# A change to a kernel

A Trainium2 kernel in raw Bass. Each change is traced through the code before it is run; then its result is given, and at the end why.

## The inputs

From the reference program:

~~~python
kernel_name = 'mk_adj_preln_d1_adj_r2_001c57'
_drawn_inputs = setup_inputs
def setup_inputs(seed: int=0):
    np.random.seed(seed)
    _w = jnp.asarray
    def _rec_inputs():
        import jax
        import jax.numpy as jnp
        _gk = jax.random.key(seed)
        x = 7.22e-05 + 1 * jax.random.normal(jax.random.fold_in(_gk, 1), (32, 256, 1024), jnp.float32)
        _a = jax.random.bernoulli(jax.random.fold_in(_gk, 2), 0.03125, (256, 256))
        _a = jnp.logical_or(_a, jnp.swapaxes(_a, -1, -2))
        _a = jnp.logical_or(_a, jnp.eye(256, dtype=bool))
        _af = _a.astype(jnp.float32)
        _af = _af * jax.random.uniform(jax.random.fold_in(_gk, 3), (256, 256), jnp.float32, 0.05, 0.0885215)
        adj = _af
        return (x, adj)
    x, adj = _rec_inputs()
    def _L0_gnn_setup():
        import jax, jax.numpy as jnp
        import numpy as np
        B, S, N = (8, 256, 1024)
        HID = 256
        K = 8
        def _construct_adj(x, k):
            Bn, Sn, Nn = x.shape
            fv = x.mean(axis=1)
            nf = fv / jnp.linalg.norm(fv, axis=1, keepdims=True)
            sim = nf[:, :, None] * nf[:, None, :]
            kk = min(k, Nn - 1)
            _, idx = jax.lax.top_k(sim, kk + 1)
            idx = idx[..., 1:]
            b_ix = jnp.arange(Bn)[:, None, None]
            r_ix = jnp.arange(Nn)[None, :, None]
            adj = jnp.zeros((Bn, Nn, Nn), x.dtype).at[b_ix, r_ix, idx].set(1.0)
            adj = jnp.maximum(adj, jnp.swapaxes(adj, 1, 2))
            d = jnp.arange(Nn)
            adj = adj.at[:, d, d].set(1.0)
            return adj
        def _gc(x, adj, W, b):
            deg = adj.sum(axis=2, keepdims=True)
            deg = jnp.where(deg == 0, jnp.ones_like(deg), deg)
            h = x @ W.T + b
            return jnp.einsum('bij,bjh->bih', adj / deg, h)
        key = jax.random.key(seed)
        k0, k1, k2 = jax.random.split(key, 3)
        x = jax.random.normal(k0, (B, S, N), jnp.float32)
        W1 = jax.random.normal(k1, (HID, S), jnp.float32) * 0.02
        b1 = jnp.zeros((HID,), jnp.float32)
        W2 = jax.random.normal(k2, (S, HID), jnp.float32) * 0.02
        b2 = jnp.zeros((S,), jnp.float32)
        return {'x': x, 'W1': W1, 'b1': b1, 'W2': W2, 'b2': b2}
    _L0_gnn_all = _L0_gnn_setup()
    _L0_gnn_in = {k: v for k, v in _L0_gnn_all.items() if k in ('b1', 'b2')}
    del _L0_gnn_all
    return {'x': x, 'adj': adj, 'L0_gnn_b1': _L0_gnn_in['b1'], 'L0_gnn_b2': _L0_gnn_in['b2']}
def setup_inputs(seed=0):
    import zlib
    import numpy as np
    out = dict(_drawn_inputs(seed))
    spreads = {'L0_gnn_b1': (0.0, 0.341), 'L0_gnn_b2': (0.0, 0.1)}
    factors = {}
    for name, (base, spread) in spreads.items():
        noise = np.random.default_rng([zlib.crc32(name.encode()), seed]).standard_normal(out[name].shape)
        drawn = base * np.exp(spread * noise) if base else spread * noise
        out[name] = jnp.asarray(drawn.astype(out[name].dtype))
    for name, factor in factors.items():
        out[name] = (out[name] * factor).astype(out[name].dtype)
    return out
~~~

## The kernel

This version passes the check below. Parts that the changes do not touch are left out, as marked.

~~~python
from contextlib import ExitStack
import numpy as np
import concourse.bass as bass
from concourse import mybir
F32 = mybir.dt.float32
F32R = mybir.dt.float32r
BF16 = mybir.dt.bfloat16
U32 = mybir.dt.uint32
ALU = mybir.AluOpType
ACT = mybir.ActivationFunctionType
AX_X = mybir.AxisListType.X
P = 128
KF = 2
S = KF * P
N = 1024
H = 512
G = 4
NX = 4
NR = 3
NH = 8
LEAD = 8
RB = 8
K_TOP = 8
NCLS = 8
NSRC = 9
T_MARK = -1e-30
M_MARK = -4.0
PAST = -5.0
BIG = -(2.0 ** 120)
C_COMMON, C_STATIC = 4, 6
D0 = float(K_TOP + 1)
# ... lines 32 to 37 left out
COLS = {}
def constants(n_groups):
# ... lines 40 to 46 left out
    parts = [
# ... lines 48 to 50 left out
        ("adj", np.tile(adj.reshape(1, -1), (P, 1))),
        ("keep_own", np.tile(keep_own.reshape(1, -1), (P, 1))),
        ("own", np.tile(own[None], (P, 1))),
        ("adj_common", np.tile(adj[None, :, C_COMMON] * D0, (P, 1))),
        ("adj_static", np.tile(adj[None, :, C_STATIC], (P, 1))),
# ... lines 56 to 68 left out
    mask = np.where(hidden[:, None], BIG, 0.0) * np.ones((1, P))
    return small, mask.astype(np.float32)
def build(nc, x, x_t, w_t, b1, b2, small, staged, out):
    NB = x.shape[0]
    LAST = NB - 1
    GROUPS = NB // G
    S_WID = small.shape[1]
    with ExitStack() as ctx:
        def sb(name, shape, dt=F32):
            return ctx.enter_context(nc.sbuf_tensor(name, shape, dt))
        def pb(name, shape, dt=F32):
            return ctx.enter_context(nc.psum_tensor(name, shape, dt))
        def sem(name):
            return ctx.enter_context(nc.semaphore(name))
        xin = sb("xin", [P, NX, KF, N])
# ... lines 84 to 88 left out
        r_hi = sb("r_hi", [P, KF, N], F32R)
# ... lines 90 to 92 left out
        code_r = sb("code_r", [P, N], BF16)
        onehot = sb("onehot", [P, 2, 2, N], F32R)
# ... lines 95 to 98 left out
        mask = sb("mask", [P, P], F32R)
        bias1 = sb("bias1", [P, KF])
        bias2 = sb("bias2", [P, KF])
        stats = sb("stats", [P, KF, 2, 6])
# ... lines 103 to 109 left out
        dst = sb("dst", [P, G])
# ... lines 111 to 116 left out
        cnt = sb("cnt", [P, 1])
        cnt_d = sb("cnt_d", [P, G * NCLS])
        mix = sb("mix", [P, 2, G, NCLS, NSRC])
        rdeg = sb("rdeg", [P, 2, G, NCLS])
        rdeg2 = sb("rdeg2", [P, 2, G])
        src1 = sb("src1", [P, KF, G, NCLS])
        src2 = sb("src2", [P, KF, 2 * G, NSRC])
        beta = sb("beta", [P, 2, KF, G, 2])
# ... lines 125 to 127 left out
        tab = sb("tab", [P, P], F32R)
# ... lines 129 to 131 left out
        XT = aux[:, H:H + S].rearrange("p (k q e) -> p k q e", k=KF, q=G)
        X1 = aux[:, H + S:H + S + KF * G * NCLS].rearrange("p (m g c) -> p m g c", m=KF, g=G)
        at = H + S + KF * G * NCLS
        DEG = aux[:, at:at + G * NCLS].rearrange("p (g c) -> p g c", g=G)
        RDS = aux[:, at + 32:at + 32 + G]
        SUMS = aux[:, at + 40:at + 40 + KF * G * 3].rearrange("p (k s g) -> p k s g", k=KF, s=3)
        PICK = aux[:, at + 64:at + 64 + K_TOP]
        NBC = aux[:, 2 * H - G * NCLS:2 * H]
        def c_(name):
            a, b = COLS[name]
            return cst[:, a:b]
        def rows_of(b, m):
            a = 32 * (b % 2) + 64 * m
            return slice(a, a + 2 * NCLS)
        def onehot_of(b, q, n):
            return onehot[q, (b // G) % 2, (b % G) // 2, n]
        def half_of(h):
            return slice(h * H, h * H + H)
        x_loaded = [sem(f"x_loaded{i}") for i in range(NX)]
        res_loaded = [sem(f"res_loaded{i}") for i in range(NR)]
        stored = [sem(f"stored{i}") for i in range(NR)]
        small_loaded = sem("small_loaded")
# ... lines 154 to 159 left out
        stats_ready = sem("stats_ready")
        std_ready = sem("std_ready")
        norm_ready = sem("norm_ready")
        h_ready = sem("h_ready")
        fv_done = sem("fv_done")
        fv_copied = sem("fv_copied")
        zero_ready = sem("zero_ready")
        code_ready = sem("code_ready")
        counted = sem("counted")
# ... lines 169 to 172 left out
        cntd_ready = sem("cntd_ready")
        cnt_done = sem("cnt_done")
        deg_ready = sem("deg_ready")
        mix_ready = sem("mix_ready")
        src1_ready = sem("src1_ready")
        x1_done = sem("x1_done")
        beta_ready = sem("beta_ready")
# ... lines 180 to 182 left out
        unit_ready = sem("unit_ready")
        l1_done = sem("l1_done")
        r_ready = sem("r_ready")
        rhi_ready = sem("rhi_ready")
        rlo_ready = sem("rlo_ready")
        prod_ready = sem("prod_ready")
        src3_ready = sem("src3_ready")
# ... lines 190 to 194 left out
        dve_stats = sem("dve_stats")
# ... lines 196 to 203 left out
        def group_at(t, step):
            k = (t + 1) // G + 1
            return k if (t + 1) % G == step and 1 < k < GROUPS else None
        def nth(b, h):
            return 2 * b + h + 1
        def pair1(b, h):
            i = h if b == 0 else 2 - (4 * b - 1 + 2 * h) % 3
            return ps[2 * i:2 * i + 2]
        def pair2(b, h):
            i = 2 - (4 * b + 2 + 2 * h) % 3
            return ps[2 * i:2 * i + 2]
        @block.sync
        def _(sp):
            x_v = x.rearrange("b (k p) n -> b p k n", p=P)
            out_v = out.rearrange("b (k p) n -> b p k n", p=P)
            def load_x(b):
                if b >= NX:
                    sp.wait_ge(h_ready, b - NX + 1)
                sp.dma_start(xin[:, b % NX], x_v[b]).then_inc(x_loaded[b % NX], 16)
            def load_res(b):
                if b >= NR:
                    sp.wait_ge(stored[b % NR], 16 * (b // NR))
                sp.dma_start(res[:, b % NR], x_v[b]).then_inc(res_loaded[b % NR], 16)
            load_x(0)
            sp.dma_start(cst[:], small).then_inc(small_loaded, 16)
            load_x(1)
            sp.dma_start(w[:], w_t.rearrange("(k p) n -> p k n", p=P)).then_inc(w_loaded, 16)
# ... lines 231 to 257 left out
        def _(act):
            def root(b):
                act.wait_ge(stats_ready, b + 1)
                nc.scalar.activation(std[:], mv[:, :, 1], ACT.Sqrt, bias=c_("eps")).then_inc(std_ready, 1)
            def normalise(b, kf):
                a, e = b % NH, b % RB
                if kf == 0:
                    act.wait_ge(norm_ready, b + 1)
                    if b >= NH:
                        act.wait_ge(hlo_ready, nth(b - NH, 1))
                last = nc.scalar.activation(
                    hb[:, a, kf], xin[:, b % NX, kf], ACT.Relu, bias=nmean[:, kf, e:e + 1],
                    scale=rstd[:, kf, e:e + 1], accum_out=h_tot[:, kf, e:e + 1])
                if kf == KF - 1:
                    last.then_inc(h_ready, 1)
            def take_sums(k):
                act.wait_ge(fv_done, k + 1)
                if k > 0:
                    act.wait_ge(code_ready, 2 * k)
                nc.scalar.activation(fv[:, 1:N], aux[:, 0:N - 1], ACT.Copy).then_inc(fv_copied, 1)
                nc.scalar.activation(fv[:, 0:1], aux[:, N - 1:N], ACT.Copy).then_inc(fv_copied, 1)
            def split_h(b, h):
                n = half_of(h)
                act.wait_ge(h_ready, b + 1)
                if b > 0:
                    act.wait_ge(h_used, nth(b - 1, h))
                nc.scalar.activation(h_hi[:, :, n], hb[:, b % NH, :, n], ACT.Copy).then_inc(hhi_ready, 1)
            def relu(b, h):
                k, g, e = b // G, b % G, b % RB
                gp = k % 2
                bank = pair1(b, h)
                if h == 0:
                    act.wait_ge(beta_ready, k + 1)
                if b > 0:
                    act.wait_ge(rlo_ready, nth(b - 1, h))
                for m in range(KF):
                    act.wait_ge(l1_done, 2 * nth(b, h) - 1 + m)
                    com = dict(bias=beta[:, gp, m, g, 0:1], scale=1.0 / (D0 * D0))
                    if h == 0:
                        nc.scalar.activation(r[:, m, K_TOP:H], bank[m][:, K_TOP:H], ACT.Relu,
                                             accum_out=src2[:, m, e, C_COMMON:C_COMMON + 1], **com)
                        last = nc.scalar.activation(
                            r[:, m, 0:K_TOP], bank[m][:, 0:K_TOP], ACT.Relu, bias=beta[:, gp, m, g, 1:2],
                            scale=rdeg2[:, gp, g:g + 1], accum_out=src2[:, m, e, C_STATIC:C_STATIC + 1])
                    else:
                        last = nc.scalar.activation(r[:, m, H:N], bank[m][:], ACT.Relu,
                                                    accum_out=src2[:, m, e, NCLS:NSRC], **com)
                    last.then_inc(r_ready, 1)
            def split_r(b, h):
                n = half_of(h)
                act.wait_ge(r_ready, 2 * nth(b, h))
                if b > 0:
                    act.wait_ge(l2_done, 2 * nth(b - 1, h))
                nc.scalar.activation(r_hi[:, :, n], r[:, :, n], ACT.Copy).then_inc(rhi_ready, 1)
# ... lines 312 to 329 left out
            split_h(1, 1)
            normalise(5, 0)
            normalise(5, 1)
            relu(0, 0)
            split_r(0, 0)
            root(6)
            relu(0, 1)
            split_r(0, 1)
            normalise(6, 0)
            root(7)
            normalise(6, 1)
            normalise(7, 0)
            normalise(7, 1)
            for t in range(LAST):
                if 0 < t < NB - LEAD:
                    normalise(t + LEAD, 0)
                    normalise(t + LEAD, 1)
                relu(t + 1, 0)
                split_r(t + 1, 0)
                if group_at(t, 0) is not None:
                    take_sums(group_at(t, 0))
                if t + 2 < NB:
                    split_h(t + 2, 0)
                relu(t + 1, 1)
                split_r(t + 1, 1)
                if t == 0:
                    take_sums(1)
                if t + 2 < NB:
                    split_h(t + 2, 1)
                if t == 0:
                    root(LEAD)
                    normalise(LEAD, 0)
                    normalise(LEAD, 1)
                if t + LEAD + 1 < NB:
                    root(t + LEAD + 1)
        @block.gpsimd
        def _(pool):
            def split_h(b, h):
                n = half_of(h)
                pool.wait_ge(hhi_ready, nth(b, h))
                for kf in range(KF):
                    last = nc.gpsimd.tensor_tensor(h_lo[:, kf, n], hb[:, b % NH, kf, n], h_hi[:, kf, n].bitcast(F32),
                                                   ALU.subtract)
                last.then_inc(hlo_ready, 1)
            def split_r(b, h):
                n = half_of(h)
                pool.wait_ge(rhi_ready, nth(b, h))
                for kf in range(KF):
                    last = nc.gpsimd.tensor_tensor(r_lo[:, kf, n], r[:, kf, n], r_hi[:, kf, n].bitcast(F32),
                                                   ALU.subtract)
                last.then_inc(rlo_ready, 1)
            def gather(k):
                pool.wait_ge(rows_ready, k + 1)
                if k > 0:
                    pool.wait_ge(xt_done, k)
                nc.gpsimd.indirect_dma_start(
                    out=xg[:], out_offset=None, in_=x_t,
                    in_offset=bass.IndirectOffsetOnAxis(ap=rows[:, 0:1], axis=0)).then_inc(gathered, 16)
            def tables(k):
                gp = k % 2
                mx = mix[:, gp, :, :, 0:NCLS]
                shape = [P, G, NCLS, NCLS]
                pool.wait_ge(deg_ready, k + 1)
                nc.gpsimd.tensor_tensor(
                    mx[:, :, :, C_STATIC], c_("adj_static").unsqueeze(1).broadcast_to([P, G, NCLS]),
                    dst[:].unsqueeze(2).broadcast_to([P, G, NCLS]),
                    ALU.mult).then_inc(pool_group, 1)
# ... lines 397 to 411 left out
            split_h(0, 0)
            split_h(0, 1)
            split_h(1, 0)
            split_h(1, 1)
            gather(0)
            tables(0)
            def products(b):
                e, gp, g = b % RB, (b // G) % 2, b % G
# ... lines 420 to 442 left out
        def _(pe):
            def first_sums():
                for q in range(G):
                    pe.wait_ge(h_ready, q + 1)
                    for h in range(2):
                        for kf in range(KF):
                            last = nc.tensor.matmul(
                                aux[32 * q:32 * q + 32, half_of(h)], c_("ones")[:, 0:32], hb[:, q, kf, half_of(h)],
                                start=(kf == 0), stop=(kf == KF - 1), tile_position=(0, 32 * q))
                last.then_inc(fv_done, 1)
# ... lines 453 to 479 left out
                                                src1[:, kf].rearrange("p g c -> p (g c)"),
                                                start=(kf == 0), stop=(kf == KF - 1), skip_group_check=True)
                last.then_inc(x1_done, 1)
            def product_hi(bank, mov, n):
                for m in range(KF):
                    for kf in range(KF):
                        for wt in (w_hi, w_lo):
                            nc.tensor.matmul(bank[m][:], wt[:, kf, m * P:m * P + P], mov[:, kf, n],
                                             start=(kf == 0 and wt is w_hi), stop=False, skip_group_check=True)
            def product_lo(bank, mov, n):
                for m in range(KF):
                    for kf in range(KF):
                        last = nc.tensor.matmul(bank[m][:], w_hi[:, kf, m * P:m * P + P], mov[:, kf, n],
                                                start=False, stop=False, skip_group_check=True)
                return last
# ... lines 495 to 507 left out
            def masks(b, h):
                pe.wait_ge(onehot_ready, b // G + 1)
                for m in range(KF):
                    q = rows_of(b, m)
                    nc.tensor.matmul(pair1(b, h)[m][:], mask[q, :], onehot_of(b, q, half_of(h)), start=False, stop=True,
                                     tile_position=(q.start, 0), skip_group_check=True).then_inc(l1_done, 1)
            def add_terms(b, h):
                pe.wait_ge(tab_ready, b + 1)
                for m in range(KF):
                    q = rows_of(b, m)
                    nc.tensor.matmul(pair2(b, h)[m][:], tab[q, :], onehot_of(b, q, half_of(h)), start=False, stop=True,
                                     tile_position=(q.start, 0), skip_group_check=True).then_inc(l2_done, 1)
            def layer2(b, h):
                n = half_of(h)
                bank = pair2(b, h)
                pe.wait_ge(rhi_ready, nth(b, h))
                product_hi(bank, r_hi, n)
                pe.wait_ge(rlo_ready, nth(b, h))
                product_lo(bank, r_lo, n)
            def class_terms(b):
                pe.wait_ge(src3_ready, b + 1)
                k = min(b // G + 1, GROUPS - 1) if b > 0 else 0
                pe.wait_ge(fv_copied, 2 * k + 2)
                for kf in range(KF):
                    for m in range(KF):
                        q = rows_of(b, m)
                        last = nc.tensor.matmul(
                            V2[q], src3[:, kf], w[:, kf, m * P:m * P + P],
                            start=(kf == 0), stop=(kf == KF - 1), tile_position=(0, q.start), skip_group_check=True)
                last.then_inc(v2_done, 1)
# ... lines 538 to 575 left out
                    column_sums(1)
                layer2(t + 1, 0)
            class_terms(LAST)
            layer2(LAST, 1)
            add_terms(LAST, 0)
            add_terms(LAST, 1)
        @block.vector
        def _(dve):
            def moments(b):
                a = b % NX
                dve.wait_ge(x_loaded[a], 16 * (b // NX + 1))
                for kf in range(KF):
                    for h in range(2):
                        last = nc.vector.bn_stats(stats[:, kf, h], xin[:, a, kf, half_of(h)])
                last.then_inc(dve_stats, 1)
                dve.wait_ge(dve_stats, b + 1)
                for kf in range(KF):
                    last = nc.vector.bn_aggr(mv[:, kf], stats[:, kf].rearrange("p a b -> p (a b)"))
                last.then_inc(stats_ready, 1)
            def scales(b):
                e = b % RB
                dve.wait_ge(std_ready, b + 1)
                nc.vector.reciprocal(rstd[:, :, e], std[:]).then_inc(dve_rstd, 1)
                dve.wait_ge(dve_rstd, b + 1)
                for kf in range(KF):
                    last = nc.vector.tensor_scalar(nmean[:, kf, e:e + 1], rstd[:, kf, e:e + 1], mv[:, kf, 0:1], -1.0,
                                                   ALU.mult, ALU.mult)
                last.then_inc(norm_ready, 1)
            def top_first(k):
                nc.vector.memset(fv[:, N:], PAST)
                dve.wait_ge(fv_copied, 2 * k + 2)
                nc.vector.max(best[:], fv[:, 0:N]).then_inc(dve_top, 1)
                nc.vector.tensor_scalar(code[:], fv[:, 0:N], 0.0, 4.0, ALU.is_equal, ALU.add).then_inc(zero_ready, 1)
            def top_next(k):
                dve.wait_ge(dve_top, 5 * k + 1)
                nc.vector.tensor_copy(first[:, 0:1], best[:, 0:1]).then_inc(dve_top, 1)
                dve.wait_ge(dve_top, 5 * k + 2)
                nc.vector.match_replace(fv[:], first[:], fv[:], T_MARK).then_inc(dve_top, 1)
                dve.wait_ge(dve_top, 5 * k + 3)
                nc.vector.max(best[:], fv[:, 0:N]).then_inc(dve_top, 1)
            def top_rows(k):
                dve.wait_ge(dve_top, 5 * k + 4)
                nc.vector.max_index(found[:], best[:], fv[:, 0:N]).then_inc(dve_pick, 1)
                dve.wait_ge(dve_pick, 4 * k + 1)
                nc.vector.tensor_copy(PICK, found[:]).then_inc(dve_pick, 1)
                dve.wait_ge(dve_pick, 4 * k + 2)
                nc.vector.tensor_tensor(picked[:], PICK, c_("pick_k"), ALU.mult).then_inc(dve_pick, 1)
                dve.wait_ge(dve_pick, 4 * k + 3)
                nc.vector.tensor_reduce(node[:], picked[:], AX_X, ALU.add).then_inc(dve_pick, 1)
                if k > 0:
                    dve.wait_ge(gathered, 16 * k)
                dve.wait_ge(dve_pick, 4 * k + 4)
                nc.vector.tensor_scalar(rows[:], node[:], c_("base")[:, k:k + 1], None, ALU.add).then_inc(rows_ready, 1)
            def top_mark(k):
                nc.vector.match_replace(fv[:, 0:N], best[:], fv[:, 0:N], M_MARK).then_inc(dve_top, 1)
            def codes(k):
                dve.wait_ge(zero_ready, 2 * k + 1)
                nc.vector.tensor_scalar(code[:, 1:K_TOP + 1], code[:, 1:K_TOP + 1], 2.0, None,
                                        ALU.add).then_inc(zero_ready, 1)
                dve.wait_ge(zero_ready, 2 * k + 2)
                dve.wait_ge(dve_top, 5 * k + 5)
                nc.vector.scalar_tensor_tensor(code_r[:, 0:N - 1], fv[:, 1:N], 0.0, code[:, 1:N], ALU.min,
                                               ALU.add).then_inc(code_ready, 1)
                nc.vector.scalar_tensor_tensor(code_r[:, N - 1:N], fv[:, 0:1], 0.0, code[:, 0:1], ALU.min,
                                               ALU.add).then_inc(code_ready, 1)
            def group_onehot(k, i):
                q = slice(64 * i, 64 * i + 64)
                dve.wait_ge(code_ready, 2 * k + 2)
                nc.vector.tensor_scalar(onehot[q, k % 2, i], code_r[q], c_("cls")[q], None, ALU.is_equal, ALU.add,
                                        accum_out=cnt[q]).then_inc(counted, 1)
            def group_counts(k):
                dve.wait_ge(counted, 2 * k + 2)
                nc.vector.tensor_scalar(cnt_d[:], c_("pick_n"), cnt[:], None, ALU.mult).then_inc(cntd_ready, 1)
            def group_twin(k, i):
                q = slice(64 * i, 64 * i + 64)
                o = slice(64 - 64 * i, 128 - 64 * i)
                last = nc.vector.tensor_scalar(onehot[o, k % 2, i], code_r[q], c_("cls")[q], None, ALU.is_equal)
                if i == 1:
                    last.then_inc(onehot_ready, 1)
            def group_degrees(k):
# ... lines 656 to 668 left out
                nc.vector.tensor_tensor(DEG, DEG, c_("own").unsqueeze(1).broadcast_to([P, G, NCLS]),
                                        ALU.add).then_inc(dve_deg, 1)
                dve.wait_ge(dve_deg, 4 * k + 3)
                nc.vector.reciprocal(RDS, DEG[:, :, C_STATIC]).then_inc(dve_deg, 1)
                nc.vector.tensor_copy(dst[:], DEG[:, :, C_STATIC])
                nc.vector.reciprocal(rdeg[:, gp], DEG).then_inc(deg_ready, 1)
                dve.wait_ge(dve_deg, 4 * k + 4)
                dve.wait_ge(deg_ready, k + 1)
                nc.vector.tensor_tensor(rdeg2[:, gp], RDS, rdeg[:, gp, :, C_STATIC], ALU.mult)
            def group_gathered(k):
                e = slice(G * (k % 2), G * (k % 2) + G)
                shape = [P, KF, G, 16]
                hg = XT[:, :, :, 0:16]
                dve.wait_ge(xt_done, k + 1)
                nc.vector.tensor_tensor(hg, hg, rstd[:, :, e].unsqueeze(3).broadcast_to(shape),
                                        ALU.mult).then_inc(dve_gnorm, 1)
                dve.wait_ge(dve_gnorm, 4 * k + 1)
                nc.vector.tensor_tensor(hg, hg, nmean[:, :, e].unsqueeze(3).broadcast_to(shape),
                                        ALU.add).then_inc(dve_gnorm, 1)
                dve.wait_ge(dve_gnorm, 4 * k + 2)
                nc.vector.tensor_scalar(hg, hg, 0.0, None, ALU.max).then_inc(dve_gnorm, 1)
                dve.wait_ge(dve_gnorm, 4 * k + 3)
                for s in range(2):
                    last = nc.vector.tensor_reduce(SUMS[:, :, 1 + s], hg[:, :, :, 8 * s:8 * s + 8], AX_X, ALU.add)
                last.then_inc(dve_gnorm, 1)
            def group_sources(k):
                gp = k % 2
                dve.wait_ge(dve_gnorm, 4 * k + 4)
                for c, s in ((slice(0, 4), 0), (slice(4, 8, 2), 1), (slice(5, 8, 2), 2)):
                    n = len(range(*c.indices(NCLS)))
                    last = nc.vector.tensor_tensor(
                        src1[:, :, :, c], rdeg[:, gp, :, c].unsqueeze(1).broadcast_to([P, KF, G, n]),
                        SUMS[:, :, s].unsqueeze(3).broadcast_to([P, KF, G, n]), ALU.mult)
                last.then_inc(src1_ready, 1)
            def group_biases(k):
                gp = k % 2
                e = slice(G * gp, G * gp + G)
                dve.wait_ge(x1_done, k + 1)
                if k == 0:
                    dve.wait_ge(bias_loaded, 32)
                nc.vector.tensor_tensor(
                    X1.rearrange("p m g c -> p m (g c)"), X1.rearrange("p m g c -> p m (g c)"),
                    bias1[:].unsqueeze(2).broadcast_to([P, KF, G * NCLS]), ALU.add).then_inc(dve_pre, 1)
                dve.wait_ge(dve_pre, k + 1)
                nc.vector.tensor_scalar(src2[:, :, e, 0:NCLS], X1, 0.0, None, ALU.max)
                nc.vector.tensor_tensor(
                    beta[:, gp], X1[:, :, :, C_COMMON:NCLS:2],
                    rdeg[:, gp, :, C_COMMON:NCLS:2].unsqueeze(1).broadcast_to([P, KF, G, 2]),
                    ALU.mult).then_inc(beta_ready, 1)
            def class_terms(b):
                dve.wait_ge(prod_ready, b + 1)
                nc.vector.tensor_reduce(
                    src3[:].rearrange("p k (d c) -> p k d c", d=2),
                    prod[:].unsqueeze(2).broadcast_to([P, KF, 2, NCLS, NSRC]), AX_X, ALU.add).then_inc(src3_ready, 1)
# ... lines 723 to 728 left out
            def finish(b, h):
                n = half_of(h)
                bank = pair2(b, h)
                if h == 0:
                    dve.wait_ge(res_loaded[b % NR], 16 * (b // NR + 1))
                for m in range(KF):
                    dve.wait_ge(l2_done, 2 * nth(b, h) - 1 + m)
                    nc.vector.scalar_tensor_tensor(res[:, b % NR, m, n], bank[m][:], bias2[:, m:m + 1],
                                                   res[:, b % NR, m, n], ALU.add, ALU.add).then_inc(out_ready, 1)
# ... lines 738 to 747 left out
            moments(5)
            top_first(0)
            top_next(0)
            top_rows(0)
            scales(5)
            top_mark(0)
            codes(0)
            group_onehot(0, 0)
            group_onehot(0, 1)
            group_counts(0)
            group_twin(0, 0)
            group_twin(0, 1)
            group_degrees(0)
            group_gathered(0)
            group_sources(0)
            moments(6)
            group_biases(0)
            scales(6)
            moments(7)
            class_terms(0)
            scales(7)
            for t in range(NB):
                if t > 0 and (t + 1) % G == 0 and (t + 1) // G < GROUPS:
                    group_biases((t + 1) // G)
                table(t)
                finish(t, 0)
                ahead = t + LEAD + 1 if t > 0 else LEAD
                if group_at(t, 1) is not None:
                    codes(group_at(t, 1))
                if group_at(t, 2) is not None:
                    group_counts(group_at(t, 2))
                if t == 2:
                    group_counts(1)
                if ahead < NB:
                    moments(ahead)
                if group_at(t, 0) is not None:
                    top_first(group_at(t, 0))
                    top_next(group_at(t, 0))
                if t == 1:
                    top_rows(1)
                    top_mark(1)
                    codes(1)
                if group_at(t, 2) is not None:
                    group_twin(group_at(t, 2), 0)
                if t == 2:
                    group_degrees(1)
                if group_at(t, 3) is not None:
                    group_degrees(group_at(t, 3))
                finish(t, 1)
                if group_at(t, 0) is not None:
                    top_rows(group_at(t, 0))
                if group_at(t, 1) is not None:
                    group_onehot(group_at(t, 1), 0)
                if t == 1:
                    group_onehot(1, 0)
                    group_onehot(1, 1)
                if group_at(t, 2) is not None:
                    group_twin(group_at(t, 2), 1)
                if group_at(t, 3) is not None:
                    group_sources(group_at(t, 3))
                if t + 1 < NB:
                    class_terms(t + 1)
                if group_at(t, 0) is not None:
                    top_mark(group_at(t, 0))
                if group_at(t, 1) is not None:
                    group_onehot(group_at(t, 1), 1)
                if group_at(t, 2) is not None:
                    group_gathered(group_at(t, 2))
                if t == 2:
                    group_gathered(1)
                    group_sources(1)
                    group_twin(1, 0)
                    group_twin(1, 1)
                if ahead < NB:
                    scales(ahead)
                if t == 0:
                    moments(LEAD + 1)
                    scales(LEAD + 1)
                    top_first(1)
                    top_next(1)
def kernel(x, adj, L0_gnn_b1, L0_gnn_b2):
    import concourse.bacc as bacc
    from concourse.bass_utils import run_bass_kernel_spmd
# ... lines 831 to 842 left out
    ins = [nc.dram_tensor(name, a.shape, F32, kind="ExternalInput").ap() for name, a in arrays.items()]
    out = nc.dram_tensor("out", arrays["x"].shape, F32, kind="ExternalOutput").ap()
# ... lines 845 to 848 left out
~~~

## The check

Each version is built for the chip and then run in the instruction-level simulator with its race detector on. The run must end, and the outputs must be finite and agree with the reference within bounds. A version can fail by a data race, a semaphore race, a deadlock, NaN or inf, wrong values, a read of memory that it has not written, or a refusal by the build. The simulator fills memory that was never written with NaN and refuses most reads of bytes that still belong to an earlier tile.

## Change 1, to the kernel above

~~~diff
--- before.py
+++ after.py
@@ -141,12 +141,13 @@
             a, b = COLS[name]
             return cst[:, a:b]
         def rows_of(b, m):
-            a = 32 * (b % 2) + 64 * m
+            a = 32 * ((b % G + 2 * m) % G)
             return slice(a, a + 2 * NCLS)
-        def onehot_of(b, q, n):
-            return onehot[q, (b // G) % 2, (b % G) // 2, n]
+        def onehot_of(b, m, n):
+            return onehot[rows_of(b, m), (b // G) % 2, m, n]
         def half_of(h):
             return slice(h * H, h * H + H)
+        x_first = sem("x_first")
         x_loaded = [sem(f"x_loaded{i}") for i in range(NX)]
         res_loaded = [sem(f"res_loaded{i}") for i in range(NR)]
         stored = [sem(f"stored{i}") for i in range(NR)]
@@ -160,6 +161,7 @@
         stats_ready = sem("stats_ready")
         std_ready = sem("std_ready")
         norm_ready = sem("norm_ready")
+        h_part = sem("h_part")
         h_ready = sem("h_ready")
         fv_done = sem("fv_done")
         fv_copied = sem("fv_copied")
@@ -173,6 +175,7 @@
         cntd_ready = sem("cntd_ready")
         cnt_done = sem("cnt_done")
         deg_ready = sem("deg_ready")
+        dst_ready = sem("dst_ready")
         mix_ready = sem("mix_ready")
         src1_ready = sem("src1_ready")
         x1_done = sem("x1_done")
@@ -183,6 +186,7 @@
         unit_ready = sem("unit_ready")
         l1_done = sem("l1_done")
         r_ready = sem("r_ready")
+        rhi_part = sem("rhi_part")
         rhi_ready = sem("rhi_ready")
         rlo_ready = sem("rlo_ready")
         prod_ready = sem("prod_ready")
@@ -224,7 +228,8 @@
                 if b >= NR:
                     sp.wait_ge(stored[b % NR], 16 * (b // NR))
                 sp.dma_start(res[:, b % NR], x_v[b]).then_inc(res_loaded[b % NR], 16)
-            load_x(0)
+            sp.dma_start(xin[:, 0, 0], x_v[0, :, 0]).then_inc(x_first, 16)
+            sp.dma_start(xin[:, 0, 1], x_v[0, :, 1]).then_inc(x_loaded[0], 16)
             sp.dma_start(cst[:], small).then_inc(small_loaded, 16)
             load_x(1)
             sp.dma_start(w[:], w_t.rearrange("(k p) n -> p k n", p=P)).then_inc(w_loaded, 16)
@@ -270,6 +275,8 @@
                     scale=rstd[:, kf, e:e + 1], accum_out=h_tot[:, kf, e:e + 1])
                 if kf == KF - 1:
                     last.then_inc(h_ready, 1)
+                elif b == G - 1:
+                    last.then_inc(h_part, 1)
             def take_sums(k):
                 act.wait_ge(fv_done, k + 1)
                 if k > 0:
@@ -282,27 +289,33 @@
                 if b > 0:
                     act.wait_ge(h_used, nth(b - 1, h))
                 nc.scalar.activation(h_hi[:, :, n], hb[:, b % NH, :, n], ACT.Copy).then_inc(hhi_ready, 1)
-            def relu(b, h):
+            def relu(b, h, m):
                 k, g, e = b // G, b % G, b % RB
                 gp = k % 2
                 bank = pair1(b, h)
+                if m == 0:
+                    if h == 0:
+                        act.wait_ge(beta_ready, k + 1)
+                    if b > 0:
+                        act.wait_ge(rlo_ready, nth(b - 1, h))
+                act.wait_ge(l1_done, 2 * nth(b, h) - 1 + m)
+                com = dict(bias=beta[:, gp, m, g, 0:1], scale=1.0 / (D0 * D0))
                 if h == 0:
-                    act.wait_ge(beta_ready, k + 1)
-                if b > 0:
-                    act.wait_ge(rlo_ready, nth(b - 1, h))
+                    nc.scalar.activation(r[:, m, K_TOP:H], bank[m][:, K_TOP:H], ACT.Relu,
+                                         accum_out=src2[:, m, e, C_COMMON:C_COMMON + 1], **com)
+                    last = nc.scalar.activation(
+                        r[:, m, 0:K_TOP], bank[m][:, 0:K_TOP], ACT.Relu, bias=beta[:, gp, m, g, 1:2],
+                        scale=rdeg2[:, gp, g:g + 1], accum_out=src2[:, m, e, C_STATIC:C_STATIC + 1])
+                else:
+                    last = nc.scalar.activation(r[:, m, H:N], bank[m][:], ACT.Relu,
+                                                accum_out=src2[:, m, e, NCLS:NSRC], **com)
+                last.then_inc(r_ready, 1)
+            def first_unit():
                 for m in range(KF):
-                    act.wait_ge(l1_done, 2 * nth(b, h) - 1 + m)
-                    com = dict(bias=beta[:, gp, m, g, 0:1], scale=1.0 / (D0 * D0))
-                    if h == 0:
-                        nc.scalar.activation(r[:, m, K_TOP:H], bank[m][:, K_TOP:H], ACT.Relu,
-                                             accum_out=src2[:, m, e, C_COMMON:C_COMMON + 1], **com)
-                        last = nc.scalar.activation(
-                            r[:, m, 0:K_TOP], bank[m][:, 0:K_TOP], ACT.Relu, bias=beta[:, gp, m, g, 1:2],
-                            scale=rdeg2[:, gp, g:g + 1], accum_out=src2[:, m, e, C_STATIC:C_STATIC + 1])
-                    else:
-                        last = nc.scalar.activation(r[:, m, H:N], bank[m][:], ACT.Relu,
-                                                    accum_out=src2[:, m, e, NCLS:NSRC], **com)
-                    last.then_inc(r_ready, 1)
+                    relu(0, 0, m)
+                    act.wait_ge(r_ready, m + 1)
+                    nc.scalar.activation(r_hi[:, m, 0:H], r[:, m, 0:H], ACT.Copy).then_inc(
+                        rhi_part if m == 0 else rhi_ready, 1)
             def split_r(b, h):
                 n = half_of(h)
                 act.wait_ge(r_ready, 2 * nth(b, h))
@@ -330,27 +343,31 @@
             split_h(1, 1)
             normalise(5, 0)
             normalise(5, 1)
-            relu(0, 0)
-            split_r(0, 0)
+            first_unit()
             root(6)
-            relu(0, 1)
+            relu(0, 1, 0)
+            relu(0, 1, 1)
             split_r(0, 1)
             normalise(6, 0)
-            root(7)
             normalise(6, 1)
-            normalise(7, 0)
-            normalise(7, 1)
             for t in range(LAST):
                 if 0 < t < NB - LEAD:
                     normalise(t + LEAD, 0)
                     normalise(t + LEAD, 1)
-                relu(t + 1, 0)
+                relu(t + 1, 0, 0)
+                relu(t + 1, 0, 1)
                 split_r(t + 1, 0)
+                if t == 0:
+                    root(7)
                 if group_at(t, 0) is not None:
                     take_sums(group_at(t, 0))
                 if t + 2 < NB:
                     split_h(t + 2, 0)
-                relu(t + 1, 1)
+                if t == 0:
+                    normalise(7, 0)
+                    normalise(7, 1)
+                relu(t + 1, 1, 0)
+                relu(t + 1, 1, 1)
                 split_r(t + 1, 1)
                 if t == 0:
                     take_sums(1)
@@ -373,8 +390,11 @@
                 last.then_inc(hlo_ready, 1)
             def split_r(b, h):
                 n = half_of(h)
-                pool.wait_ge(rhi_ready, nth(b, h))
                 for kf in range(KF):
+                    if b == 0 and h == 0 and kf == 0:
+                        pool.wait_ge(rhi_part, 1)
+                    else:
+                        pool.wait_ge(rhi_ready, nth(b, h))
                     last = nc.gpsimd.tensor_tensor(r_lo[:, kf, n], r[:, kf, n], r_hi[:, kf, n].bitcast(F32),
                                                    ALU.subtract)
                 last.then_inc(rlo_ready, 1)
@@ -390,6 +410,7 @@
                 mx = mix[:, gp, :, :, 0:NCLS]
                 shape = [P, G, NCLS, NCLS]
                 pool.wait_ge(deg_ready, k + 1)
+                pool.wait_ge(dst_ready, k + 1)
                 nc.gpsimd.tensor_tensor(
                     mx[:, :, :, C_STATIC], c_("adj_static").unsqueeze(1).broadcast_to([P, G, NCLS]),
                     dst[:].unsqueeze(2).broadcast_to([P, G, NCLS]),
@@ -412,8 +433,8 @@
             split_h(0, 0)
             split_h(0, 1)
             split_h(1, 0)
+            gather(0)
             split_h(1, 1)
-            gather(0)
             tables(0)
             def products(b):
                 e, gp, g = b % RB, (b // G) % 2, b % G
@@ -443,9 +464,12 @@
         def _(pe):
             def first_sums():
                 for q in range(G):
-                    pe.wait_ge(h_ready, q + 1)
-                    for h in range(2):
-                        for kf in range(KF):
+                    for kf in range(KF):
+                        if q == G - 1 and kf == 0:
+                            pe.wait_ge(h_part, 1)
+                        else:
+                            pe.wait_ge(h_ready, q + 1)
+                        for h in range(2):
                             last = nc.tensor.matmul(
                                 aux[32 * q:32 * q + 32, half_of(h)], c_("ones")[:, 0:32], hb[:, q, kf, half_of(h)],
                                 start=(kf == 0), stop=(kf == KF - 1), tile_position=(0, 32 * q))
@@ -480,15 +504,15 @@
                                                 src1[:, kf].rearrange("p g c -> p (g c)"),
                                                 start=(kf == 0), stop=(kf == KF - 1), skip_group_check=True)
                 last.then_inc(x1_done, 1)
-            def product_hi(bank, mov, n):
-                for m in range(KF):
-                    for kf in range(KF):
+            def product_hi(bank, mov, n, kfs=range(KF)):
+                for kf in kfs:
+                    for m in range(KF):
                         for wt in (w_hi, w_lo):
                             nc.tensor.matmul(bank[m][:], wt[:, kf, m * P:m * P + P], mov[:, kf, n],
                                              start=(kf == 0 and wt is w_hi), stop=False, skip_group_check=True)
             def product_lo(bank, mov, n):
-                for m in range(KF):
-                    for kf in range(KF):
+                for kf in range(KF):
+                    for m in range(KF):
                         last = nc.tensor.matmul(bank[m][:], w_hi[:, kf, m * P:m * P + P], mov[:, kf, n],
                                                 start=False, stop=False, skip_group_check=True)
                 return last
@@ -509,19 +533,27 @@
                 pe.wait_ge(onehot_ready, b // G + 1)
                 for m in range(KF):
                     q = rows_of(b, m)
-                    nc.tensor.matmul(pair1(b, h)[m][:], mask[q, :], onehot_of(b, q, half_of(h)), start=False, stop=True,
+                    nc.tensor.matmul(pair1(b, h)[m][:], mask[q, :], onehot_of(b, m, half_of(h)), start=False, stop=True,
                                      tile_position=(q.start, 0), skip_group_check=True).then_inc(l1_done, 1)
             def add_terms(b, h):
                 pe.wait_ge(tab_ready, b + 1)
                 for m in range(KF):
                     q = rows_of(b, m)
-                    nc.tensor.matmul(pair2(b, h)[m][:], tab[q, :], onehot_of(b, q, half_of(h)), start=False, stop=True,
+                    nc.tensor.matmul(pair2(b, h)[m][:], tab[q, :], onehot_of(b, m, half_of(h)), start=False, stop=True,
                                      tile_position=(q.start, 0), skip_group_check=True).then_inc(l2_done, 1)
-            def layer2(b, h):
+            def layer2(b, h, between=None):
                 n = half_of(h)
                 bank = pair2(b, h)
-                pe.wait_ge(rhi_ready, nth(b, h))
-                product_hi(bank, r_hi, n)
+                if b == 0 and h == 0:
+                    pe.wait_ge(rhi_part, 1)
+                    product_hi(bank, r_hi, n, [0])
+                    pe.wait_ge(rhi_ready, 1)
+                    product_hi(bank, r_hi, n, [1])
+                else:
+                    pe.wait_ge(rhi_ready, nth(b, h))
+                    product_hi(bank, r_hi, n)
+                if between is not None:
+                    between()
                 pe.wait_ge(rlo_ready, nth(b, h))
                 product_lo(bank, r_lo, n)
             def class_terms(b):
@@ -576,22 +608,29 @@
                     column_sums(1)
                 layer2(t + 1, 0)
             class_terms(LAST)
-            layer2(LAST, 1)
-            add_terms(LAST, 0)
+            layer2(LAST, 1, lambda: add_terms(LAST, 0))
             add_terms(LAST, 1)
         @block.vector
         def _(dve):
-            def moments(b):
+            def spreads(b, kf):
                 a = b % NX
-                dve.wait_ge(x_loaded[a], 16 * (b // NX + 1))
-                for kf in range(KF):
-                    for h in range(2):
-                        last = nc.vector.bn_stats(stats[:, kf, h], xin[:, a, kf, half_of(h)])
-                last.then_inc(dve_stats, 1)
+                if b == 0 and kf == 0:
+                    dve.wait_ge(x_first, 16)
+                else:
+                    dve.wait_ge(x_loaded[a], 16 * (b // NX + 1))
+                for h in range(2):
+                    last = nc.vector.bn_stats(stats[:, kf, h], xin[:, a, kf, half_of(h)])
+                if kf == KF - 1:
+                    last.then_inc(dve_stats, 1)
+            def join(b):
                 dve.wait_ge(dve_stats, b + 1)
                 for kf in range(KF):
                     last = nc.vector.bn_aggr(mv[:, kf], stats[:, kf].rearrange("p a b -> p (a b)"))
                 last.then_inc(stats_ready, 1)
+            def moments(b):
+                spreads(b, 0)
+                spreads(b, 1)
+                join(b)
             def scales(b):
                 e = b % RB
                 dve.wait_ge(std_ready, b + 1)
@@ -611,6 +650,7 @@
                 nc.vector.tensor_copy(first[:, 0:1], best[:, 0:1]).then_inc(dve_top, 1)
                 dve.wait_ge(dve_top, 5 * k + 2)
                 nc.vector.match_replace(fv[:], first[:], fv[:], T_MARK).then_inc(dve_top, 1)
+            def top_best(k):
                 dve.wait_ge(dve_top, 5 * k + 3)
                 nc.vector.max(best[:], fv[:, 0:N]).then_inc(dve_top, 1)
             def top_rows(k):
@@ -638,18 +678,17 @@
                                                ALU.add).then_inc(code_ready, 1)
                 nc.vector.scalar_tensor_tensor(code_r[:, N - 1:N], fv[:, 0:1], 0.0, code[:, 0:1], ALU.min,
                                                ALU.add).then_inc(code_ready, 1)
-            def group_onehot(k, i):
-                q = slice(64 * i, 64 * i + 64)
+            def group_onehot(k):
                 dve.wait_ge(code_ready, 2 * k + 2)
-                nc.vector.tensor_scalar(onehot[q, k % 2, i], code_r[q], c_("cls")[q], None, ALU.is_equal, ALU.add,
-                                        accum_out=cnt[q]).then_inc(counted, 1)
+                nc.vector.tensor_scalar(onehot[:, k % 2, 0], code_r[:], c_("cls"), None, ALU.is_equal, ALU.add,
+                                        accum_out=cnt[:]).then_inc(counted, 1)
             def group_counts(k):
-                dve.wait_ge(counted, 2 * k + 2)
+                dve.wait_ge(counted, k + 1)
                 nc.vector.tensor_scalar(cnt_d[:], c_("pick_n"), cnt[:], None, ALU.mult).then_inc(cntd_ready, 1)
             def group_twin(k, i):
                 q = slice(64 * i, 64 * i + 64)
                 o = slice(64 - 64 * i, 128 - 64 * i)
-                last = nc.vector.tensor_scalar(onehot[o, k % 2, i], code_r[q], c_("cls")[q], None, ALU.is_equal)
+                last = nc.vector.tensor_scalar(onehot[o, k % 2, 1], code_r[q], c_("cls")[q], None, ALU.is_equal)
                 if i == 1:
                     last.then_inc(onehot_ready, 1)
             def group_degrees(k):
@@ -669,9 +708,11 @@
                 nc.vector.tensor_tensor(DEG, DEG, c_("own").unsqueeze(1).broadcast_to([P, G, NCLS]),
                                         ALU.add).then_inc(dve_deg, 1)
                 dve.wait_ge(dve_deg, 4 * k + 3)
+                nc.vector.reciprocal(rdeg[:, gp], DEG).then_inc(deg_ready, 1)
+            def group_factors(k):
+                gp = k % 2
+                nc.vector.tensor_copy(dst[:], DEG[:, :, C_STATIC]).then_inc(dst_ready, 1)
                 nc.vector.reciprocal(RDS, DEG[:, :, C_STATIC]).then_inc(dve_deg, 1)
-                nc.vector.tensor_copy(dst[:], DEG[:, :, C_STATIC])
-                nc.vector.reciprocal(rdeg[:, gp], DEG).then_inc(deg_ready, 1)
                 dve.wait_ge(dve_deg, 4 * k + 4)
                 dve.wait_ge(deg_ready, k + 1)
                 nc.vector.tensor_tensor(rdeg2[:, gp], RDS, rdeg[:, gp, :, C_STATIC], ALU.mult)
@@ -748,83 +789,93 @@
             moments(5)
             top_first(0)
             top_next(0)
+            top_best(0)
             top_rows(0)
-            scales(5)
             top_mark(0)
             codes(0)
-            group_onehot(0, 0)
-            group_onehot(0, 1)
+            group_onehot(0)
             group_counts(0)
+            scales(5)
+            group_degrees(0)
+            group_factors(0)
+            group_gathered(0)
+            group_sources(0)
             group_twin(0, 0)
             group_twin(0, 1)
-            group_degrees(0)
-            group_gathered(0)
-            group_sources(0)
+            group_biases(0)
             moments(6)
-            group_biases(0)
             scales(6)
-            moments(7)
+            spreads(7, 0)
             class_terms(0)
-            scales(7)
             for t in range(NB):
-                if t > 0 and (t + 1) % G == 0 and (t + 1) // G < GROUPS:
+                ahead = t + LEAD + 1 if t > 0 else LEAD
+                if group_at(t, 0) is not None or t == LAST - G:
                     group_biases((t + 1) // G)
                 table(t)
+                if t == 1:
+                    top_best(1)
                 finish(t, 0)
-                ahead = t + LEAD + 1 if t > 0 else LEAD
+                if t == 0:
+                    spreads(7, 1)
+                    join(7)
+                    scales(7)
+                if t == 1:
+                    top_rows(1)
+                if t == 2:
+                    group_onehot(1)
+                    group_counts(1)
+                    group_degrees(1)
+                    group_factors(1)
+                    group_gathered(1)
                 if group_at(t, 1) is not None:
                     codes(group_at(t, 1))
                 if group_at(t, 2) is not None:
                     group_counts(group_at(t, 2))
-                if t == 2:
-                    group_counts(1)
-                if ahead < NB:
+                if ahead < NB and t != 2:
                     moments(ahead)
                 if group_at(t, 0) is not None:
                     top_first(group_at(t, 0))
                     top_next(group_at(t, 0))
-                if t == 1:
-                    top_rows(1)
-                    top_mark(1)
-                    codes(1)
+                    top_best(group_at(t, 0))
                 if group_at(t, 2) is not None:
-                    group_twin(group_at(t, 2), 0)
-                if t == 2:
-                    group_degrees(1)
+                    group_twin(group_at(t, 2), 1)
                 if group_at(t, 3) is not None:
                     group_degrees(group_at(t, 3))
+                    group_factors(group_at(t, 3))
                 finish(t, 1)
+                if t == 0:
+                    moments(LEAD + 1)
+                if t == 1:
+                    top_mark(1)
+                if t == 2:
+                    group_sources(1)
+                    group_twin(1, 0)
+                    group_twin(1, 1)
                 if group_at(t, 0) is not None:
                     top_rows(group_at(t, 0))
                 if group_at(t, 1) is not None:
-                    group_onehot(group_at(t, 1), 0)
-                if t == 1:
-                    group_onehot(1, 0)
-                    group_onehot(1, 1)
-                if group_at(t, 2) is not None:
-                    group_twin(group_at(t, 2), 1)
+                    group_onehot(group_at(t, 1))
                 if group_at(t, 3) is not None:
                     group_sources(group_at(t, 3))
                 if t + 1 < NB:
                     class_terms(t + 1)
+                if t == 0:
+                    top_first(1)
+                    top_next(1)
+                if t == 1:
+                    codes(1)
+                if t == 2:
+                    moments(ahead)
                 if group_at(t, 0) is not None:
                     top_mark(group_at(t, 0))
                 if group_at(t, 1) is not None:
-                    group_onehot(group_at(t, 1), 1)
+                    group_twin(group_at(t, 1), 0)
                 if group_at(t, 2) is not None:
                     group_gathered(group_at(t, 2))
-                if t == 2:
-                    group_gathered(1)
-                    group_sources(1)
-                    group_twin(1, 0)
-                    group_twin(1, 1)
                 if ahead < NB:
                     scales(ahead)
                 if t == 0:
-                    moments(LEAD + 1)
                     scales(LEAD + 1)
-                    top_first(1)
-                    top_next(1)
 def kernel(x, adj, L0_gnn_b1, L0_gnn_b2):
     import concourse.bacc as bacc
     from concourse.bass_utils import run_bass_kernel_spmd
~~~

### Trace

**Step 1. The hunks in order.**
- `rows_of` takes quadrant `(b % G + 2*m) % G`; `onehot_of` is indexed by m; semaphore `x_first` is added.
- Semaphores `h_part`, `dst_ready` and `rhi_part` are added.
- SP splits `load_x(0)` over `x_first` and `x_loaded[0]`.
- ACT: `h_part` in `normalise`; `relu` per m; `first_unit`; `root(7)` and `normalise(7, *)` move into t = 0.
- Pool: `split_r` waits `rhi_part`; `tables` waits `dst_ready`; `gather(0)` moves up.
- PE: `first_sums` waits per kf; `product_hi/lo` order; `layer2` split, and `between`.
- DVE: `moments` becomes `spreads` and `join`; `top_best`; whole-width `group_onehot` with `counted` once per group; twins into `onehot[.., 1]`; `group_factors`.
- DVE main order: many calls move, among them `moments(LEAD + 1)`.

**Step 2. One-hot rows.** Does each matmul find its own sample?
- `fv` holds sample g in rows 32g on. `onehot[:, k % 2, 0]` keeps that place, and m = 0 reads row 32g.
- The twin moves 0–63 to 64–127 and back in index 1, and m = 1 reads 32*((g+2)%4).
- b = 0 gives 0, 64; b = 1 gives 32, 96; b = 2 gives 64, 0; b = 31 (g = 3) gives 96, 32. These agree.
- `V2[q]` and `tab[q, :]` go through the same `rows_of`. `table` is left out, so its row choice is unseen; the set of rows per b is the old one.

**Step 3. Counts.** `counted` rises once per group and `group_counts` waits `k + 1`. `cnt[:]` is written whole by one instruction before that.
- Reuse: `group_onehot(2)` comes at t = 4 after `finish(4, 1)`. Buffer 0 was last read for b = 3, whose `l2_done` was already waited for in `finish(3, 1)`. That order closes it.

**Step 4. Split load.** `spreads(0, 0)` waits `x_first` 16 and reads only kf = 0; `spreads(0, 1)` waits `x_loaded[0]` 16. `load_x(4)` later brings that semaphore to 32, which is the value `16 * (4 // 4 + 1)`. Consistent.

**Step 5. `h_part`, `rhi_part`.** `h_part` is raised only for b = 3, kf = 0, and `first_sums` waits for 1 exactly at q = 3, kf = 0. In `first_unit` the m = 0 copy raises `rhi_part`, the m = 1 copy `rhi_ready`, so `rhi_ready` is 1 after unit (0,0). `product_hi(.., [0])` opens both banks with `start` at kf = 0, `w_hi`; `[1]` accumulates. The counts hold.

**Step 6. `group_factors`.** `dst` is written with `dst_ready` and Pool now waits for it as well as for `deg_ready`. `RDS` raises `dve_deg` to 4k + 4 before `rdeg2` reads it. Whether PE uses the now earlier `deg_ready` is in lines left out.

**Step 7. `normalise(7)` inside t = 0.** A cycle? ACT `root(7)` needs `stats_ready` 8 from `join(7)`, which follows `finish(0, 0)`, which needs `add_terms(0, 0)` and `table(0)`. Those need relu of sample 0 only, already issued on ACT. `scales(7)` follows, then `normalise(7)`. Nothing printed closes a cycle; PE's loop body is left out.

**Step 8. Group biases and top-k.** Old trips: t = 3, 7, …, 27. New: `group_at(t, 0)` gives t = 3…23, and `LAST - G` is 27. Equal. `dve_top` still rises five times per group: first 1, next 2, best 1, mark 1.

**Step 9. The statistics chain with its moved calls.** `mv` carries no sample index: `bn_aggr(mv[:, kf], ...)` writes it, `root` reads `mv[:, :, 1]`, and `scales` reads `mv[:, kf, 0:1]`. One buffer serves every sample, so `join(b + 1)` must follow `root(b)` and `scales(b)`.
- Prologue: `moments(6)`, `scales(6)`, `spreads(7, 0)`: only `stats` is touched before `join(7)`, and `scales(6)` has waited `std_ready` 7. Good.
- t = 0 after `finish(0, 0)`: `spreads(7, 1)`, `join(7)`, `scales(7)`. Good.
- t = 0 next: `ahead` is LEAD = 8, so `moments(8)` runs and raises `stats_ready` to 9. Then `finish(0, 1)`, then `if t == 0: moments(LEAD + 1)`, that is `moments(9)`. Then `class_terms(1)`, `top_first(1)`, `top_next(1)`, and only then `scales(8)` and `scales(9)`.
- Previously `moments(LEAD + 1)` followed `scales(ahead)`, whose `dve.wait_ge(std_ready, b + 1)` at b = 8 made DVE wait until ACT had read `mv`.

**Step 10. Does another line order `join(9)` after `root(8)`?**
- `join(9)` waits `dve_stats` 10, raised by DVE itself. `spreads(9, *)` waits `x_loaded[1]` at 48, a load gated by `h_ready` 6.
- `finish(0, 1)` waits `l2_done` 3 and 4, which come from PE on sample 0.
- ACT issues `root(8)` after `relu(1, 1, *)`, `split_r(1, 1)` and `take_sums(1)`, and waits `stats_ready` 9. None of the DVE waits before `join(9)` needs `std_ready` 9; that wait stands after it.
- So the DVE write of `mv` for sample 9 and the ACT read of `mv[:, :, 1]` for sample 8 are unordered. The Trainium skill's architecture overview says engines run in parallel and synchronise only through semaphores, and that unsynced access to the same memory is a hazard.

**Step 11. The value as well.** DVE's own order puts `bn_aggr` of sample 9 before `scales(8)`, so `nmean` for sample 8 takes sample 9's mean on every schedule. Its `rstd` may also come from sample 9. The numbers would be finite but wrong for sample 8. Is a deadlock possible here? `normalise(8)` waits `norm_ready` 9 from `scales(8)`, which waits `std_ready` 9 from `root(8)`; `top_first(1)` needs `fv_copied` 4, given before `root(8)`. No cycle.

**Step 12. The other trips.** t = 1: `moments(10)` then `scales(10)`. t = 2: `moments(11)` after `class_terms(3)`, then `scales(11)`. t = 23: `moments(32)` is excluded by `ahead < NB`. Only t = 0 has two `moments` before a `scales`.

**Step 13. The last hunk on PE.** `layer2(LAST, 1, ...)` runs `add_terms(LAST, 0)` between its hi and lo products; that writes `pair2(LAST, 0)`, other banks than `pair2(LAST, 1)`. `tab_ready` 32 comes from `table(31)` after `class_terms(LAST)`. Nothing found.

**Step 14. Weighing.** The unordered pair on `mv` exists on every run, and a race detector meets it while the kernel runs, before any output is compared. Wrong values for sample 8 would come second. The forecast is a data race on `mv` between `join(9)` on DVE and `root(8)` on ACT.

Verdict before the run: it fails with a data race (chance of passing: 4 in 100).

### Result

The version failed with a data race.

~~~text
PsumBankConflict: PSUM bank conflict (core 0): PE WRITE(ps1) and the earlier Activation READ(ps1) both use PSUM bank 1, partitions 0-31, and nothing orders them: the earlier instruction is Activation instruction #31 and engine PE is only synchronized with Activation instructions through #29.
Prior Instruction I-310 : ACT Activation out=[dt.float32@r_set+1024:[[2048, 128], [1, 8]], dt.float32@src2_set+78:[[144, 128], [1, 1]]] in=[dt.float32@ps1_set:[[512, 128], [1, 8]], dt.float32@beta_set+9:[[32, 128], [1, 1]], dt.float32@rdeg2_set:[[8, 128], [1, 1]], 0] func=ActivationFunctionType.Relu  update:S[r_ready]++1
Current Instruction I-2064 :  PE Matmult out=[dt.float32@ps1_set:[[512, 128], [1, 512]]] in=[dt.float32r@r_hi_set:[[2048, 128], [1, 512]], dt.float32r@w_hi_set+128:[[512, 128], [1, 128]]] start_tensor_calc=True stop_tensor_calc=False tile_size=(128, 128) tile_position=(0, 0) 
~~~

## Trying a fix

The current instruction is a PE matmul writing `ps1` from `r_hi` offset 0 and `w_hi` offset 128: kf = 0, m = 1. The earlier one, Activation #31, is the short read in `relu(0, 0, 1)`: `r` offset 1024 and `src2` offset 78 = 72 + 6. `pair1(0, 0)` and `pair2(0, 0)` are both `ps[0:2]`. The new `rhi_part` rises on the m = 0 copy, #29; #30 and #31 follow. `product_hi(bank, r_hi, n, [0])` then writes both banks. PE needs m = 0 alone after `rhi_part`, and `r_ready` 2 before bank 1; waiting there for both banks would give up the early half. Separately, step 10's `join(9)` is not ordered after `root(8)`, and overwrites `mv` before `scales(8)`: `moments(LEAD + 1)` must follow `scales(ahead)`.

~~~diff
--- before.py
+++ after.py
@@ -505,7 +505,7 @@
                                                 start=(kf == 0), stop=(kf == KF - 1), skip_group_check=True)
                 last.then_inc(x1_done, 1)
-            def product_hi(bank, mov, n, kfs=range(KF)):
+            def product_hi(bank, mov, n, kfs=range(KF), ms=range(KF)):
                 for kf in kfs:
-                    for m in range(KF):
+                    for m in ms:
                         for wt in (w_hi, w_lo):
                             nc.tensor.matmul(bank[m][:], wt[:, kf, m * P:m * P + P], mov[:, kf, n],
@@ -547,5 +547,7 @@
                 if b == 0 and h == 0:
                     pe.wait_ge(rhi_part, 1)
-                    product_hi(bank, r_hi, n, [0])
+                    product_hi(bank, r_hi, n, [0], [0])
+                    pe.wait_ge(r_ready, 2)
+                    product_hi(bank, r_hi, n, [0], [1])
                     pe.wait_ge(rhi_ready, 1)
                     product_hi(bank, r_hi, n, [1])
@@ -844,6 +846,4 @@
                     group_factors(group_at(t, 3))
                 finish(t, 1)
-                if t == 0:
-                    moments(LEAD + 1)
                 if t == 1:
                     top_mark(1)
@@ -876,4 +876,5 @@
                     scales(ahead)
                 if t == 0:
+                    moments(LEAD + 1)
                     scales(LEAD + 1)
 def kernel(x, adj, L0_gnn_b1, L0_gnn_b2):
~~~

`r_ready` 2 comes from #31, so the bank 1 write follows both reads, and bank 0 was read before #29. Each bank still opens with `start` once. The third `r_ready` increment follows ACT's own wait for 2, so the count is safe. With `scales(8)` first, `mv` is read before `join(9)`, as in the old order. The main risk lies in left-out PE lines: the earlier calls of group 1 at t = 2 and the `aux` reads after `deg_ready` could hide another fault. Chance of passing: 73 in 100.

The patched version passed the check.

The run confirms that the patched version passes; it was not run on a chip. The two `product_hi` calls and `r_ready` 2 cure the bank fault and keep m = 0 early, giving up only m = 1 of kf = 0 before that wait. Moving `moments(LEAD + 1)` takes back that part of the change; no run tested this hunk alone, so it rests on the printed order. The forecast named left-out PE lines as a risk; none showed.

## Why change 1 failed

The rule comes from the message and from the Trainium skill's PSUM page: a TensorE write and a ScalarE read of one bank × quadrant must be ordered; where they overlap in time they raise `PSUM_COLLISION`, and the read mostly returns wrong data. Before the change, PE waited `rhi_ready` 1, raised only after both m had been read.

On a chip the run can end with that error and wrong data when the two overlap; not run.

The trace in hindsight. The forecast was right in kind, but by another cause: the run stopped on ps1, not on `mv`. Step 14's "The forecast is a data race on `mv` between `join(9)` on DVE and `root(8)` on ACT" is false as the first fault. Step 5 was the decisive miss: it noted that `product_hi(.., [0])` "opens both banks" and closed on "The counts hold" without comparing `pair2(0, 0)` with `pair1(0, 0)`.

The `mv` fault of steps 9 to 11 follows from the printed code, but no run reported it. The patched version lacks it, because `moments(LEAD + 1)` now follows `scales(ahead)`. Steps 2, 6 and 7 leaned on left-out lines.

To carry over. When a wait is split so that a matmul starts on half of an operand, compute which PSUM banks that half writes and check that each bank's last reader is covered by some wait that stands before the first write to that bank, not just that the operand is ready.
